# A change to a kernel

A Trainium2 kernel in raw Bass. Each change is traced through the code before it is run; then its result is given, and at the end why.

## The inputs

From the reference program:

~~~python
kernel_name = 'mk_prb_d1_jaxref_r4_de8ee5'
~~~

The reference program's inputs, by name, type and shape:

~~~text
L0_attn_X: float32 [8, 512, 256]
L0_attn_Wq: float32 [16, 256, 128]
L0_attn_bq: float32 [16, 128]
L0_attn_Wk: float32 [16, 256, 128]
L0_attn_bk: float32 [16, 128]
L0_attn_Wv: float32 [16, 256, 64]
L0_attn_bv: float32 [16, 64]
L0_attn_Wo: float32 [1024, 256]
L0_attn_bo: float32 [256]
L0_attn_gamma: float32 [256]
L0_attn_beta: float32 [256]
L0_attn_lam: float32 []
L0_ffn_switch_w: float32 [256, 8]
L0_ffn_switch_b: float32 [8]
L0_ffn_w1: float32 [8, 256, 1024]
L0_ffn_b1: float32 [8, 1024]
L0_ffn_w2: float32 [8, 1024, 256]
L0_ffn_b2: float32 [8, 256]
~~~

## The kernel

This version passes the check below. Parts that the changes do not touch are left out, as marked.

~~~python
from contextlib import ExitStack
import concourse.bass as bass
from concourse import mybir
F32 = mybir.dt.float32
F32R = mybir.dt.float32r
I32 = mybir.dt.int32
U32 = mybir.dt.uint32
ALU = mybir.AluOpType
ACT = mybir.ActivationFunctionType
AXX = mybir.AxisListType.X
P, LOG_P = 128, 7
B, S, E = 8, 512, 256
H, D = 16, 64
T = B * S
NT = T // P
KT = E // P
# ... lines 17 to 28 left out
QT = S // P
# ... lines 30 to 33 left out
C_ID, C_UP, C_T = 0, P, 2 * P
# ... lines 35 to 37 left out
SC = SLOTS // P
M_HIGH, M_UNIT = P, P + 48
M_PAIR = M_UNIT + NT
MARKS = M_PAIR + NE * PAIR_TILES
def width(n):
    return FS if n < PAIR_TILES else 1
MOMENT_STEPS, RECIPROCAL_STEP = 9, 5
def moments_first(nc, step, stats, mom):
    v = nc.vector
    mean, dif, ve, rec = (mom[:, k, :] for k in (0, 2, 3, 4))
    v.tensor_tensor(mean, stats[:, :, 1], stats[:, :, 4], ALU.add)
    v.tensor_tensor(dif, stats[:, :, 1], stats[:, :, 4], ALU.subtract)
    step(v.tensor_tensor(ve, stats[:, :, 2], stats[:, :, 5], ALU.add))
    v.tensor_scalar(mean, mean, 0.5, None, ALU.mult)
    v.tensor_scalar(dif, dif, 0.5, None, ALU.mult)
    step(v.tensor_scalar(ve, ve, 1.0 / E, EPS, ALU.mult, ALU.add))
    step(v.tensor_tensor(dif, dif, dif, ALU.mult))
    step(v.tensor_tensor(ve, ve, dif, ALU.add))
    step(v.reciprocal(rec, ve))
def moments_second(nc, dve, step, mom, s_root, roots):
    v = nc.vector
    rstd, dif, ve, root = (mom[:, k, :] for k in (1, 2, 3, 5))
    dve.wait_ge(s_root, roots)
    step(v.tensor_tensor(dif, root, root, ALU.mult))
    step(v.tensor_tensor(dif, dif, ve, ALU.mult))
    step(v.tensor_scalar(dif, dif, -0.5, 1.5, ALU.mult, ALU.add))
    step(v.tensor_tensor(rstd, root, dif, ALU.mult))
GROUP = 2 * P
GROUPS = T // GROUP
# ... lines 67 to 72 stand in the diff
ROUTE_FROM = 452
ROUTE_OPS = (1,) * 8 + (0, 0, 2, 1) + (2,) * 8 + (1,) * 6 + (2,) * 2 + (1,) * 5
ONE_HOTS_FROM = 480
POOL_HOTS = 20
def front_stage(nc, ins, wp_d, xn_d, oW_d, oP_d, consts, slot_u, prob, tile_expert, token, ahead, s_ost):
    with ExitStack() as ctx:
        def sb(name, shape, dt=F32):
            return ctx.enter_context(nc.sbuf_tensor(name, shape, dt))
        def ps(name, shape):
            return ctx.enter_context(nc.psum_tensor(name, shape, F32))
        def sem(name):
            return ctx.enter_context(nc.semaphore(name))
        def then(first, second):
            with ExitStack() as early:
                was = [early.enter_context(nc.sbuf_tensor(*x)) for x in first]
            return was, [ctx.enter_context(nc.sbuf_tensor(*x)) for x in second]
        tne = [P, NT, NE]
        with ExitStack() as early:
            xl = [early.enter_context(nc.sbuf_tensor(f"xl{b}", [P, KT, S], F32R)) for b in (1, 0)][::-1]
            xn = early.enter_context(nc.sbuf_tensor("xn", [P, 2, S], F32))
        with ExitStack() as early:
            _, exr, oh, inc, exc, ones, col, den, line, column, column_u, high_hot, low_hot, marks, plan = (
                early.enter_context(nc.sbuf_tensor(name, shape, U32 if name == "column_u" else F32))
                for name, shape in (
                    ("xl_last", [P, KT, S]), ("ex_r", tne), ("oh", tne), ("inc", [P, NE, NT]), ("exc", [P, NE, NT]),
                    ("ones", [P, P]), ("col", [P, NT]), ("den", [P, NT]), ("line", [P, NT]), ("column", [P, NT]),
                    ("column_u", [P, NT]), ("high_hot", [P, NT, SC]), ("low_hot", [P, NT, P]),
                    ("marks", [P, MARKS]), ("plan", [P, 14 * NE])))
        sb("x_home", [P, 2, T])
# ... lines 102 to 134 left out
        p_tr, p_pv = ps("p_tr", [P, QT, P]), ps("p_pv", [P, S])
# ... lines 136 to 147 left out
        s_wvhi, s_wvlo = sem("w_vhi"), sem("w_vlo")
# ... lines 149 to 156 left out
        s_proj, s_hi, s_lo, s_vp, s_v = sem("a_proj"), sem("a_hi"), sem("a_lo"), sem("a_vp"), sem("a_v")
# ... lines 158 to 161 left out
        ident = consts[:, C_ID:C_ID + P]
# ... lines 163 to 189 left out
        def weights(j, part, what, u, k):
            o = (0 if what == "q" else KT * 2 * P) + k * 2 * P + u * P
            return w[j][:, part, o:o + P]
        def x_part(batch, part, k, a, b):
            if part == 0:
                return xh[batch % 2][:, k, a:b]
            return xl[batch % 2][:, k, a:b]
        def wv_of(pair, part, of=wv):
            return of[pair // 2 % 2][:, part, :, pair % 2 * P:(pair % 2 + 1) * P]
        def unit_of(pair):
            return (0, 1) if pair == 0 else (pair + 1,) if pair + 1 < NPAIRS else ()
        def with_logits(n):
            return n // 2 % QT == 0
        def v_banks(n):
            own = bank_of(n, "v")
            if n == 0:
                return [(p_tr[:, :, :].rearrange("p k s -> p (k s)"), 0), (p_pv[:, :], 0)]
            return [(own[:, :], 0), (p_pv[:, :], 0)] if with_logits(n) else [(own[:, :], 0), (own[:, :], 2 * P)]
        def raw_x(n):
            a = n % PER_BATCH * GROUP
            return xn[:, :, a:a + GROUP]
        def bank_of_x(n):
            return pX[min(n, PER_BATCH)]
        def group_at(pair):
            if pair % PAIRS in X_PAIRS and batch_of(pair) + 1 < B:
                return PER_BATCH * (batch_of(pair) + 1) + X_PAIRS.index(pair % PAIRS)
            return None
        def normed(n):
            return 2 * n + 2 - PER_BATCH if n >= PER_BATCH else n + 1
# ... lines 219 to 228 stand in the diff
                        queue.dma_start(qs[j][u][part * D:(part + 1) * D, m, :].bitcast(F32),
                                        a[:, part, :].bitcast(F32)).then_inc(s_dup[j][u], 16)
                else:
                    for half in range(2):
                        queue.dma_start(ks[j][u][half * D:(half + 1) * D, m, :, :].bitcast(F32),
                                        a[:, :, :].bitcast(F32)).then_inc(s_dup[j][u], 16)
        block = ctx.enter_context(nc.Block())
        @block.sync
        def _(sp):
            def load_x(n):
                if n >= PER_BATCH and n % PER_BATCH == 0:
                    sp.wait_ge(s_xst, 16 * n)
                    sp.wait_ge(s_xtr, n)
                sp.dma_start(raw_x(n), x_v[n]).then_inc(s_x[n], 16)
            def load_raw(pair):
                if pair >= 2:
                    sp.wait_ge(s_wqlo, 2 * (pair - 2) + 2)
                sp.dma_start(raw[pair % 2][:, :], ins["w_attn"][pair, :, 0:WQK]).then_inc(s_raw[pair % 2], 16)
            def load_raw_v(pair):
                if pair >= 4:
                    sp.wait_ge(s_vp, 2 * (pair // 2 - 2) + 2)
                    sp.wait_ge(s_wst[pair % 2], 32 * ((pair - 4) // 2 + 1))
                sp.dma_start(wv_of(pair, 1, wv_raw),
                             ins["w_attn"][pair, :, WQK:WPAIR].rearrange("p (k d) -> p k d", d=P)
                             ).then_inc(s_rawv[pair % 2], 16)
            def store_w(pair):
                j = pair % 2
                sp.wait_ge(s_wvlo, pair + 1)
                sp.dma_start(wp_d[pair, :, :, WQK:WPAIR].rearrange("p a (k d) -> p a k d", d=P),
# ... lines 258 to 268 left out
                sp.wait_ge(s_vp, 2 * (it - 2) + 2)
                for c in range(2):
                    if it < QT + 2:
                        sp.wait_ge(s_wst[c], 32 * (it - 1))
                    sp.dma_start(wv[a][:, :, :, c * P:(c + 1) * P].bitcast(F32),
                                 wp_d[(2 * it + c) % PAIRS, :, :, WQK:WPAIR].rearrange("p a (k d) -> p a k d", d=P)
                                 ).then_inc(s_wv[a], 16)
            def spread(u, what, pair):
                n = 4 * pair + 2 * u + (what == "k")
                sp.wait_ge(s_lo, n + 1)
                spread_by(sp, u, what, pair)
            def store_o(pair):
                batch = batch_of(pair)
                sp.wait_ge(s_o, pair + 1)
                h, a, b = pair % PAIRS, batch * S, (batch + 1) * S
                if whole(pair):
                    sp.dma_start(oW_d[h, :, a:b], oT_whole).then_inc(s_ost, 16)
                else:
                    sp.dma_start(oP_d[h - WHOLE, :, :, a:b], oT[:, :, :].bitcast(F32)).then_inc(s_ost, 16)
            load_x(0)
            load_x(1)
            sp.dma_start(consts[:, :], ins["consts"]).then_inc(s_const, 16)
            load_raw(0)
            sp.dma_start(bias[:, :, :], ins["attn_bias"]).then_inc(s_bias, 16)
            sp.dma_start(lam[:, :], ins["lam"]).then_inc(s_bias, 16)
            load_raw_v(0)
            load_raw(1)
            load_raw_v(1)
            sp.dma_start(sw[:, :, :], ins["sw"]).then_inc(s_sw, 16)
# ... lines 298 to 310 stand in the diff
                if pair == NPAIRS - PAIRS:
                    sp.wait_ge(s_proj, 4 * pair)
                    sp.wait_ge(s_vp, pair)
                    sp.wait_ge(s_xst, 16 * GROUPS)
                    sp.dma_start(marks[:, :], ins["marks"]).then_inc(s_marks, 16)
                if pair + 1 < NPAIRS:
                    for what in "qk":
                        spread(0, what, pair + 1)
                if pair >= 2:
                    store_o(pair - 2)
                if pair % 2 == 0 and QT <= pair // 2 + 2 < ITERS:
                    load_wv(pair // 2 + 2)
                if pair + 3 < PAIRS:
                    load_raw(pair + 3)
                if pair + 1 < NPAIRS:
                    spread(1, "q", pair + 1)
                if pair + 4 < PAIRS:
                    load_raw_v(pair + 4)
                if pair + 2 < PAIRS:
                    store_w(pair + 2)
                if pair + 1 < NPAIRS:
                    spread(1, "k", pair + 1)
                if PAIRS <= pair + 3 < NPAIRS:
                    load_w(pair + 3)
                if pair % PAIRS == X_PAIRS[1] + 1 and batch_of(pair) + 2 < B:
                    for n in range(PER_BATCH):
                        load_x(PER_BATCH * (batch_of(pair) + 2) + n)
            sp.wait_ge(s_route, 1)
            sp.wait_ge(s_proj, 4 * NPAIRS)
# ... lines 340 to 348 left out
        def _(pool):
            def low_v(pair):
                pool.wait_ge(s_wvhi, pair + 1)
                nc.gpsimd.tensor_tensor(wv_of(pair, 1), wv_of(pair, 1, wv_raw), wv_of(pair, 0).bitcast(F32),
                                        ALU.subtract).then_inc(s_wvlo, 1)
            def store_xn(n):
                if n < PER_BATCH:
                    pool.wait_ge(s_xn, normed(n))
                pool.wait_ge(s_xnd, normed(n))
                pool.dma_start(xn_v[n], raw_x(n)).then_inc(s_xst, 16)
            def low_qk(pair, half):
                pool.wait_ge(s_wqhi, 2 * pair + half + 1)
                j, a, b = pair % 2, half * HALF, (half + 1) * HALF
                nc.gpsimd.tensor_tensor(w[j][:, 1, a:b], raw[j][:, a:b], w[j][:, 0, a:b].bitcast(F32),
                                        ALU.subtract).then_inc(s_wqlo, 1)
            for e in range(NE):
                last_op = nc.gpsimd.memset(weight[:, e:e + 1], float(NE - e))
            last_op.then_inc(s_ones, 1)
            low_qk(0, 0)
            low_qk(0, 1)
            for n in range(PER_BATCH):
                store_xn(n)
            low_v(0)
            pool.wait_ge(s_swhi, 1)
            nc.gpsimd.tensor_tensor(wv[0][:, 1, :, 2 * P:WVC], sw[:, :, :], wv[0][:, 0, :, 2 * P:WVC].bitcast(F32),
                                    ALU.subtract).then_inc(s_swlo, 1)
            low_qk(1, 0)
            low_qk(1, 1)
            low_v(1)
            for g in range(STEPS):
                pair, st = g // TPP, g % TPP
                pool.wait_ge(s_rec, g + 1)
                e2 = ex[:, g % EX, 1, :]
# ... lines 382 to 388 stand in the diff
                if pair + 2 < PAIRS:
                    if st == 3:
                        low_qk(pair + 2, 0)
                    if st == 5:
                        low_qk(pair + 2, 1)
                if st == X_STEP and group_at(pair):
                    store_xn(group_at(pair))
                if g == ONES_STEP:
                    pool.wait_ge(s_proj, 4 * (pair + 1))
                    pool.wait_ge(s_xst, 16 * GROUPS)
                    nc.gpsimd.memset(ones[:, :], 1.0).then_inc(s_ones, 1)
                if 0 <= g - ONE_HOTS_FROM < POOL_HOTS:
                    if g == ONE_HOTS_FROM:
                        pool.wait_ge(s_slots, 1)
                        pool.wait_ge(s_marks, 16)
                    one_hot(nc.gpsimd, g - ONE_HOTS_FROM, s_hot)
                if g == STEPS - 4:
                    pool.wait_ge(s_token, 1)
                    pool.wait_ge(s_xst, 16 * GROUPS)
                    ahead.gather(pool, 0, 0)
                if g == STEPS - 3:
                    ahead.gather(pool, 0, 1)
            for s in range(FS):
                ahead.gather(pool, 1, s)
        @block.scalar
        def _(act):
            def high_v(pair):
                act.wait_ge(s_rawv[pair % 2], 16 * (pair // 2 + 1))
                nc.scalar.copy(wv_of(pair, 0), wv_of(pair, 1, wv_raw)).then_inc(s_wvhi, 1)
# ... lines 418 to 446 left out
                u, j = int(what[1]), pair % 2
                act.wait_ge(s_proj, n + 1)
                if pair >= 1:
                    act.wait_ge(s_dup[1 - j][u], 16 * DUPS * ((pair - 1) // 2 + 1))
                if n == 0:
                    act.wait_ge(s_bq, 1)
                b = bias[:, pair % PAIRS, bias_of[what[0]] + u:bias_of[what[0]] + u + 1]
                nc.scalar.activation(parts[what[0]][u][:, 0, :], bank_of(pair, what)[:, :],
                                     ACT.Identity, bias=b).then_inc(s_hi, 1)
            def copy_pT(g):
                pair, st = g // TPP, g % TPP
                act.wait_ge(s_tr, g + 1)
                if st == 0 and pair >= 2:
                    act.wait_ge(s_pv, pair - 1)
                qt = st % QT
                nc.scalar.copy(pT[pair % 2][st // QT][:, :, qt * P:(qt + 1) * P], p_tr[:, :, :]).then_inc(s_pT, 1)
            def copy_o(pair):
                act.wait_ge(s_pv, pair + 1)
                if pair >= 1:
                    act.wait_ge(s_ost, 16 * pair)
                if whole(pair):
                    nc.scalar.copy(oT_whole, p_pv[:, :]).then_inc(s_o, 1)
                else:
                    nc.scalar.copy(oT[:, 0, :], p_pv[:, :]).then_inc(s_ohi, 1)
            root()
            for n in range(PER_BATCH):
                normalise(n)
            scale_q(0)
            high_qk(0, 0)
            for n in range(PER_BATCH):
                x_high(n)
            high_qk(0, 1)
# ... lines 479 to 485 stand in the diff
            high_part(0, "q1")
            high_part(0, "k1")
            scale_q(1)
            high_qk(1, 0)
            high_qk(1, 1)
            high_v(1)
            for g in range(STEPS):
                pair, st = g // TPP, g % TPP
                if st == 2 and pair >= 2:
                    copy_o(pair - 2)
                what = AT_STEP.get(st - 1)
                if what and pair + 1 < NPAIRS:
                    high_part(pair + 1, what)
                if st == X_STEP + 1 and group_at(pair):
                    x_high(group_at(pair))
                if g >= LAG:
                    copy_pT(g - LAG)
                for m in range(2):
                    act.wait_ge(s_max, g + 1)
                    if m == 0 and g >= EX:
                        act.wait_ge(s_comb, g - EX + 1)
                    nc.scalar.activation(ex[:, g % EX, m, :], p_score[g % 2][:, m, :], ACT.Exp,
                                         bias=nmax[:, g % 2, m:m + 1],
                                         accum_out=rsum[:, g % 4, m:m + 1]).then_inc(s_exp, 1)
# ... lines 510 to 516 stand in the diff
                if pair + 2 < PAIRS:
                    if st == 1:
                        scale_q(pair + 2)
                    if st == 2:
                        high_qk(pair + 2, 0)
                    if st == 4:
                        high_qk(pair + 2, 1)
            def w1_high(n):
                act.wait_ge(ahead.landed["w1"][n], 16)
                for k in range(KT):
                    nc.scalar.copy(ahead.tiles["w1p"][n][:, 0, k, :], ahead.tiles["w1"][n][:, k, :]
                                   ).then_inc(ahead.s_w1hi, 1)
                    yield
            first, second = w1_high(0), w1_high(1)
            copy_pT(STEPS - 4)
            act.wait_ge(s_table, 1)
            act.wait_ge(s_route, 1)
            next(first)
            copy_pT(STEPS - 3)
            next(first)
            copy_o(NPAIRS - 2)
            copy_pT(STEPS - 2)
            act.wait_ge(ahead.s_tr, 1)
            nc.scalar.copy(ahead.xsp[0][:, 0, :, :], ahead.p_x[0][:, :, :]).then_inc(ahead.s_xhi, 1)
            copy_pT(STEPS - 1)
            next(second)
            next(second)
            nc.scalar.activation(ahead.warm[:, :], consts[:, 0:4], ACT.Gelu_apprx_tanh)
        @block.vector
        def _(dve):
# ... lines 547 to 626 left out
            def routing():
# ... lines 628 to 675 left out
                count = inc[:, :, NT - 1:NT]
                dve.wait_ge(s_marks, 16)
                eu, ep = [P, NE, NT], [P, NE, PAIR_TILES]
                step(vec.tensor_tensor(units_of, count.to_broadcast(eu),
# ... lines 680 to 685 left out
                step(vec.tensor_tensor(pairs_of, count.to_broadcast(ep),
# ... lines 687 to 772 left out
            def low_part(pair, what):
# ... lines 774 to 777 left out
                vec.scalar_tensor_tensor(out=parts[what[0]][u][:, 1, :], in0=bank_of(pair, what)[:, :], scalar=b,
                                         in1=parts[what[0]][u][:, 0, :].bitcast(F32),
                                         op0=ALU.add, op1=ALU.subtract).then_inc(s_lo, 1)
# ... lines 781 to 824 left out
            for g in range(STEPS):
# ... lines 826 to 864 left out
                for _ in range(ROUTE_OPS[g - ROUTE_FROM] if 0 <= g - ROUTE_FROM < len(ROUTE_OPS) else 0):
                    next(route_on)
            assert next(route_on, "over") == "over"
            for g in range(STEPS - 2, STEPS):
                reciprocals(g)
            combine(STEPS - 2)
            combine(STEPS - 1)
            def w1_low(n):
                for k in range(KT):
                    dve.wait_ge(ahead.s_w1hi, KT * n + k + 1)
                    w1p = ahead.tiles["w1p"][n]
                    vec.tensor_tensor(w1p[:, 1, k, :], ahead.tiles["w1"][n][:, k, :], w1p[:, 0, k, :].bitcast(F32),
                                      ALU.subtract).then_inc(ahead.s_w1lo, 1)
            w1_low(0)
            low_o(NPAIRS - 2)
            dve.wait_ge(ahead.s_xhi, 1)
            vec.tensor_tensor(ahead.xsp[0][:, 1, :, :], ahead.p_x[0][:, :, :], ahead.xsp[0][:, 0, :, :].bitcast(F32),
                              ALU.subtract).then_inc(ahead.s_xlo, 1)
            w1_low(1)
        @block.tensor
        def _(pe):
            def transpose_x(n):
                if n < PER_BATCH:
                    pe.wait_ge(s_xn, normed(n))
                else:
                    pe.wait_ge(s_o, group_pair(n) - 1)
                pe.wait_ge(s_xnd, normed(n))
                for k in range(KT):
                    for s in range(2):
                        last_op = nc.tensor.transpose(bank_of_x(n)[:, k, s * P:(s + 1) * P],
                                                      raw_x(n)[:, s, k * P:(k + 1) * P], ident)
# ... lines 896 to 901 stand in the diff
                pe.wait_ge(s_rd, ONEHOT)
                nc.tensor.matmul(pR, upper, oh[:, :, :], start=True, stop=True)
                nc.tensor.matmul(pC, ones[:, :], oh[:, :, :], start=True, stop=True).then_inc(s_rank, 1)
            def project(pair, what):
                n = 4 * pair + ORDER.index(what)
                j, u, batch = pair % 2, int(what[1]), batch_of(pair)
                bank = bank_of(pair, what)
                if what == "q0":
                    if pair >= 1:
                        pe.wait_ge(s_lo, 4 * pair - 1)
                    if pair == RANK_PAIR + 2:
                        pe.wait_ge(s_rd, ONEHOT + 3)
                    if pair < PAIRS:
                        pe.wait_ge(s_wqlo, 2 * pair + 1)
                    else:
                        pe.wait_ge(s_w[j], 16 * ((pair - PAIRS) // 2 + 1))
                    pe.wait_ge(s_xlo, PER_BATCH * (batch + 1))
                elif what == "k0":
                    if pair >= 1:
                        pe.wait_ge(s_lo, 4 * pair)
                    if pair < PAIRS:
                        pe.wait_ge(s_wqlo, 2 * pair + 2)
                elif what == "q1":
                    pe.wait_ge(s_lo, 4 * pair + 2)
                elif pair >= 1:
                    pe.wait_ge(s_v, pair + 1)
                else:
                    pe.wait_ge(s_lo, 1)
                for k in range(KT):
# ... lines 931 to 934 left out
            def values(n):
                it, half = n // 2, n % 2
                batch, columns = batch_of(2 * it), WVC if with_logits(n) else 2 * P
                if n >= 1:
                    pe.wait_ge(s_lo, 4 * n + 1)
# ... lines 940 to 969 left out
            def transposes(g):
# ... lines 971 to 975 left out
                for k in range(QT):
                    last_op = nc.tensor.transpose(p_tr[:, k, :], pm[:, g % 4, k * P:(k + 1) * P], ident)
# ... lines 978 to 985 left out
                    if pair >= 1:
                        pe.wait_ge(s_o, pair)
                    if group_at(pair + 1):
                        pe.wait_ge(s_xlo, group_at(pair + 1) + 1)
                for k in key_tiles:
                    for u in range(2):
                        c = j * P + u * D
                        last_op = nc.tensor.matmul(p_pv[u * D:(u + 1) * D, :], v[it % 2][:, k, c:c + D],
                                                   pT[j][u][:, k, :], start=(k == 0), stop=(k == QT - 1))
                if key_tiles[-1] == QT - 1:
                    last_op.then_inc(ahead.s_last_pv if pair == NPAIRS - 1 else s_pv, 1)
            def find_tokens(quarter):
                if quarter == 0:
                    pe.wait_ge(s_lo, 4 * NPAIRS)
                    pe.wait_ge(s_v, NPAIRS)
                    pe.wait_ge(s_hot, POOL_HOTS)
                    pe.wait_ge(s_hot_dve, NT - POOL_HOTS)
                for c in range(NT // 4 * quarter, NT // 4 * (quarter + 1)):
                    last_op = nc.tensor.matmul(p_token, low_hot_of(c), high_hot[:, c, :],
                                               start=(c == 0), stop=(c == NT - 1))
                if quarter == 3:
                    last_op.then_inc(s_table, 1)
            def first_transposes():
                pe.wait_ge(s_token, 1)
                pe.wait_ge(ahead.landed["xs"][0], 16 * FS)
                for k in range(KT):
                    for s in range(FS):
                        last_op = nc.tensor.transpose(ahead.p_x[0][:, k, s * P:(s + 1) * P],
# ... lines 1014 to 1021 stand in the diff
                pair, st = g // TPP, g % TPP
                scores(g)
                if g >= LAG:
                    transposes(g - LAG)
                if st == PV_FIRST and 1 <= pair < NPAIRS - 1:
                    times_v(pair - 1, (0, 1))
                if st == PV_LAST and pair >= 2:
                    times_v(pair - 2, (2, 3))
                if pair == NPAIRS - 1 and st in FIND_AT:
                    find_tokens(FIND_AT.index(st))
                if g == RANK_STEP:
                    ranks()
                if st in AT_STEP and pair + 1 < NPAIRS:
                    project(pair + 1, AT_STEP[st])
                if g == 1:
                    values(0)
                if st == V_STEP and pair + 1 < NPAIRS:
                    values(pair + 1)
                if st == X_STEP and group_at(pair):
                    transpose_x(group_at(pair))
            transposes(STEPS - 4)
            times_v(NPAIRS - 2, (0, 1))
            transposes(STEPS - 3)
            times_v(NPAIRS - 2, (2, 3))
            transposes(STEPS - 2)
            first_transposes()
            transposes(STEPS - 1)
            times_v(NPAIRS - 1, range(QT))
class Ahead:
    def __init__(self, nc, ins, xn_d, tile_expert, token, oT, warm, sem):
# ... lines 1052 to 1059 left out
        with ExitStack() as early:
            def two(name, shape, dt=F32):
                return [early.enter_context(nc.sbuf_tensor(f"{name}_{j}", shape, dt)) for j in range(2)]
# ... lines 1063 to 1068 left out
        with ExitStack() as early:
            for bank in range(6):
                early.enter_context(nc.psum_tensor(f"bank{bank}", [P, S], F32))
            self.p_x = [early.enter_context(nc.psum_tensor(f"p_x{j}", [P, KT, FFN_TILE], F32)) for j in range(2)]
# ... lines 1073 to 1086 left out
def ffn_and_output_stage(nc, ins, ys_d, oW_d, oP_d, consts, tile_expert, slot_u, prob, ahead, s_oT, out):
    with ExitStack() as ctx:
        def sb(name, shape, dt=F32):
            return ctx.enter_context(nc.sbuf_tensor(name, shape, dt))
        def ps(name, shape):
            return ctx.enter_context(nc.psum_tensor(name, shape, F32))
        def sem(name):
            return ctx.enter_context(nc.semaphore(name))
# ... lines 1095 to 1101 left out
        def then(first, second):
            with ExitStack() as early:
                was = [early.enter_context(nc.sbuf_tensor(*x)) for x in first]
            return was, [ctx.enter_context(nc.sbuf_tensor(*x)) for x in second]
# ... lines 1106 to 1152 left out
        ident = consts[:, C_ID:C_ID + P]
# ... lines 1154 to 1169 left out
        class Turn:
            def __init__(self, n, j, half, exact):
                self.n, self.j, self.half, self.exact = n, j, half, exact
                self.half_next = half + 1 if j == 1 else half
                self.half_before = half - 1 if j == 0 else half
                self.fs, self.fs_next, self.fs_before = (width(n + d) if exact else FS for d in (0, 1, -1))
            def after(self, k):
                return self.n >= k if self.exact else True
            def first(self):
                return self.exact and self.n == 0
            def x_in_middle(self):
                return self.exact and self.has(1) and (self.n == 0 or self.fs_next == 1)
            def second(self):
                return self.exact and self.n == 1
            def has(self, k):
                return self.n + k < FFN_TILES if self.exact else True
# ... lines 1186 to 1201 left out
        def _(sp):
            def body(t):
                n, j = t.n, t.j
                if t.has(2):
# ... lines 1206 to 1208 left out
                if t.has(1):
# ... lines 1210 to 1213 left out
                if t.has(2):
# ... lines 1215 to 1218 left out
                if t.has(1):
                    ahead.load(sp, 1 - j, "b2", e1)
                if t.exact and n == 1:
# ... lines 1222 to 1224 left out
            def store(n, j, fs):
                sp.wait_ge(s_yb, n + 1)
                if fs == 1:
# ... lines 1228 to 1231 left out
                                 ).then_inc(s_st[j], 16)
            x_v = ins["x"].rearrange("(n s p) e -> n p s e", s=2, p=P)
            out_v = out.rearrange("(n s p) e -> n p s e", s=2, p=P)
            oW_v = oW_d.rearrange("h p t -> p h t")
            oP_v = oP_d.rearrange("h p c t -> p c h t")
            def load_x(n):
                if n >= R:
                    sp.wait_ge(s_out, 2 * (n - R) + 2)
                sp.dma_start(x[n % R][:, :, :], x_v[n]).then_inc(s_x[n % R], 16)
            def load_whole(n):
                if n >= 2:
                    sp.wait_ge(s_ohi, n - 1)
                    sp.wait_ge(s_olo, n - 1)
                sp.dma_start(of[n % 2][:, :, :], oW_v[:, :, n * G:(n + 1) * G]).then_inc(s_of[n % 2], 16)
            def load_parts(n):
                op_free(sp, n)
                for c in range(2):
                    sp.dma_start(op[n % OPS][:, c, WHOLE:PAIRS, :].bitcast(F32), oP_v[:, c, :, n * G:(n + 1) * G]
                                 ).then_inc(s_op[n % OPS], 16)
            def first_of_output():
                sp.dma_start(wo[:, :, :], ins["wo"]).then_inc(s_wo, 16)
                sp.dma_start(rows[:, :, :], ins["out_rows"]).then_inc(s_rows_in, 16)
                sp.wait_ge(s_oT, 16 * B * PAIRS)
                for n in range(R):
                    load_x(n)
            def first_o():
                sp.wait_ge(s_w1lo, KT * FFN_TILES)
                load_whole(0)
# ... lines 1260 to 1267 stand in the diff
                sp.wait_ge(s_out, 2 * n + 2)
                sp.dma_start(out_v[n], acc[n % R][:, :, :]).then_inc(s_ost[n % R], 16)
            for n in range(GROUPS):
                if n + OPS < GROUPS:
                    load_whole(n + OPS)
                    load_parts(n + OPS)
                if n >= 2:
                    store_out(n - 2)
                    if n - 2 + R < GROUPS:
                        load_x(n - 2 + R)
            store_out(GROUPS - 2)
            store_out(GROUPS - 1)
            for r in range(R):
                sp.wait_ge(s_ost[r], 16 * (GROUPS // R))
            sp.wait_ge(s_st[0], 16 * (LOOPED // 2 + 1))
            sp.wait_ge(s_st[1], 16 * (LOOPED // 2))
        @block.gpsimd
        def _(pool):
            nc.gpsimd.memset(ones[:, :], 1.0).then_inc(s_ones, 1)
            nc.gpsimd.memset(bo_rows[:, :], 0.0).then_inc(s_ones, 1)
            def gather(n):
                pool.wait_ge(s_tr, n - 1)
                for s in range(width(n)):
                    ahead.gather(pool, n, s)
            for n in range(FFN_TILES):
                if n + 2 < FFN_TILES:
                    gather(n + 2)
                if n == 0:
# ... lines 1296 to 1325 left out
        def _(act):
            def x_high(n, j, fresh, fs):
# ... lines 1328 to 1330 left out
                nc.scalar.copy(xsp[j][:, 0, :, 0:fs * P], p_x[j][:, :, 0:fs * P]).then_inc(s_xhi, 1)
            def body(t):
# ... lines 1333 to 1336 left out
                for g in range(HG):
# ... lines 1338 to 1340 left out
                    for c in range(2):
                        f = 2 * g + c
                        nc.scalar.activation(h[:, g, c, 0:t.fs * P], p_h[g % 2][:, c, 0:t.fs * P], ACT.Gelu_apprx_tanh,
                                             bias=b1[j][:, f:f + 1]).then_inc(s_gelu, 1)
                    act.wait_ge(s_gelu, n * FT + 2 * g + 2)
                    nc.scalar.copy(hp[j][:, 0, 2 * g:2 * g + 2, 0:t.fs * P], h[:, g, :, 0:t.fs * P]).then_inc(s_hhi, 1)
                    if g == X_AT and t.x_in_middle():
                        x_high(n + 1, 1 - j, t.first(), t.fs_next)
                    if g == X_AT and not t.has(1):
                        act.wait_ge(s_w2[j], 16 * (t.half + 1))
                        nc.scalar.copy(w2p[j][:, 0, 0:HALF_F, :], w2[j][:, 0:HALF_F, :]).then_inc(s_w2hi, 1)
                if t.has(1) and not t.x_in_middle():
                    x_high(n + 1, 1 - j, not t.after(1), t.fs_next)
                if not t.has(1):
# ... lines 1355 to 1358 left out
                if t.exact and n == 1:
# ... lines 1360 to 1400 left out
        def _(dve):
            v = nc.vector
            def x_low(n, j, fs):
                dve.wait_ge(s_xhi, n + 1)
                v.tensor_tensor(xsp[j][:, 1, :, 0:fs * P], p_x[j][:, :, 0:fs * P],
                                xsp[j][:, 0, :, 0:fs * P].bitcast(F32), ALU.subtract).then_inc(s_xlo, 1)
            def w1_high(n, j, half, k, fresh):
                if k == 0:
                    dve.wait_ge(s_w1[j], 16 * (half + 1))
                    if not fresh:
                        dve.wait_ge(s_h, HG * (n - 1))
                v.tensor_copy(w1p[j][:, 0, k, :], w1[j][:, k, :]).then_inc(s_w1hi, 1)
            def w1_low(n, j, k):
                dve.wait_ge(s_w1hi, KT * n + k + 1)
                v.tensor_tensor(w1p[j][:, 1, k, :], w1[j][:, k, :], w1p[j][:, 0, k, :].bitcast(F32),
                                ALU.subtract).then_inc(s_w1lo, 1)
            def add_b2(n, j, half, fresh, fs):
                dve.wait_ge(s_y, n + 1)
                dve.wait_ge(s_b2[j], 16 * (half + 1))
                if not fresh:
                    dve.wait_ge(s_st[j], 16 * half)
                v.tensor_tensor(y[j][:, 0:fs, :], p_y[j][:, 0:fs, :],
                                b2[j][:, :].unsqueeze(1).to_broadcast([P, fs, E]), ALU.add).then_inc(s_yb, 1)
            def body(t):
                n, j = t.n, t.j
                if t.first():
                    dve.wait_ge(s_w2[0], 16)
                    v.tensor_copy(w2p[0][:, 0, :, :], w2[0][:, :, :]).then_inc(s_w2hi, 1)
                    dve.wait_ge(s_w2hi, 1)
                    v.tensor_tensor(w2p[0][:, 1, :, :], w2[0][:, :, :], w2p[0][:, 0, :, :].bitcast(F32), ALU.subtract
                                    ).then_inc(s_w2lo, 1)
                if t.second():
                    for k in range(KT):
# ... lines 1434 to 1439 stand in the diff
                        dve.wait_ge(s_y, n - 1)
                    v.tensor_tensor(hp[j][:, 1, 2 * g:2 * g + 2, 0:t.fs * P], h[:, g, :, 0:t.fs * P],
                                    hp[j][:, 0, 2 * g:2 * g + 2, 0:t.fs * P].bitcast(F32), ALU.subtract
                                    ).then_inc(s_hlo, 1)
# ... lines 1444 to 1452 stand in the diff
                if not t.has(1):
                    dve.wait_ge(s_w2hi_rest, 1)
                    v.tensor_tensor(w2p[j][:, 1, HALF_F:FT, :], w2[j][:, HALF_F:FT, :],
                                    w2p[j][:, 0, HALF_F:FT, :].bitcast(F32), ALU.subtract).then_inc(s_w2lo_dve, 1)
                if t.exact and n == 1:
                    dve.wait_ge(ahead.s_last_hi, 1)
                    v.tensor_tensor(ahead.oT[:, 1, :], ahead.p_last[:, :], ahead.oT[:, 0, :].bitcast(F32), ALU.subtract
                                    ).then_inc(ahead.s_last_lo, 1)
                if t.after(1):
                    add_b2(n - 1, 1 - j, t.half_before, not t.after(3), t.fs_before)
            assert HG == 2 * KT
            def output_weights(n):
                half = PAIRS // 2
                if n == WO_FROM:
                    dve.wait_ge(s_rows_in, 16)
                    v.tensor_scalar(rows[:, 1:3, :], rows[:, 1:3, :], OUT_SCALE, None, ALU.mult).then_inc(s_scaled, 1)
                    dve.wait_ge(s_wo, 16)
                    v.tensor_reduce(wo_mean[:, 0:half], wo[:, 0:half, :], AXX, ALU.add).then_inc(s_mean, 1)
                    v.tensor_reduce(bo_mean[:, :], rows[:, 0, :], AXX, ALU.add).then_inc(s_mean, 1)
                elif n == WO_FROM + 1:
                    v.tensor_reduce(wo_mean[:, half:PAIRS], wo[:, half:PAIRS, :], AXX, ALU.add).then_inc(s_mean, 1)
                    dve.wait_ge(s_mean, 3)
                    v.tensor_scalar(wo_mean[:, :], wo_mean[:, :], 1.0 / E, None, ALU.mult).then_inc(s_mean, 1)
                    v.tensor_scalar(bo_mean[:, :], bo_mean[:, :], 1.0 / E, None, ALU.mult).then_inc(s_mean, 1)
                    dve.wait_ge(s_mean, 5)
                    v.tensor_scalar(rows[:, 0, :], rows[:, 0, :], bo_mean[:, 0:1], None, ALU.subtract
                                    ).then_inc(s_centred, 1)
                elif n in (WO_FROM + 2, WO_FROM + 3):
                    a = half * (n - WO_FROM - 2)
# ... lines 1482 to 1559 left out
        def _(pe):
            def transposes(n, j, half, fresh, fs):
                pe.wait_ge(s_xs[j], 16 * FS * (half + 1) if fs == FS else 16 * (PAIR_TILES // 2 * (FS - 1) + half + 1))
                if not fresh:
                    pe.wait_ge(s_xlo, n - 1)
                for k in range(KT):
                    for s in range(fs):
                        last_op = nc.tensor.transpose(p_x[j][:, k, s * P:(s + 1) * P],
                                                      xs[j][s][:, k * P:(k + 1) * P], ident)
                last_op.then_inc(s_tr, 1)
            def hidden(t):
# ... lines 1571 to 1573 left out
                for g in range(HG):
                    if t.after(1) or g >= 2:
                        pe.wait_ge(s_gelu, (n * HG + g - 1) * 2)
                    for f in range(2 * g, 2 * g + 2):
                        for k in range(KT):
                            for c, (a, b) in enumerate(THREE):
                                last_op = nc.tensor.matmul(
                                    p_h[g % 2][:, f % 2, 0:t.fs * P], w1p[j][:, a, k, f * P:(f + 1) * P],
                                    xsp[j][:, b, k, 0:t.fs * P],
                                    start=(k == 0 and c == 0), stop=(k == KT - 1 and c == 2))
                    last_op.then_inc(s_h, 1)
                    if g == X_AT and t.x_in_middle():
                        transposes(n + 1, 1 - j, t.half_next, t.first(), t.fs_next)
            def outputs(n, j, fresh, fs, last=False):
# ... lines 1588 to 1591 left out
                for s in range(fs):
# ... lines 1593 to 1600 left out
            def body(t):
                hidden(t)
                if t.has(1) and not t.x_in_middle():
                    transposes(t.n + 1, 1 - t.j, t.half_next, not t.after(1), t.fs_next)
# ... lines 1605 to 1624 left out
def build(nc, ins, out):
# ... lines 1626 to 1630 left out
    with ExitStack() as ctx:
        def sb(name, shape, dt=F32):
            return ctx.enter_context(nc.sbuf_tensor(name, shape, dt))
# ... lines 1634 to 1689 left out
~~~

## The check

Each version is built for the chip and then run in the instruction-level simulator with its race detector on. The run must end, and the outputs must be finite and agree with the reference within bounds. A version can fail by a data race, a semaphore race, a deadlock, NaN or inf, wrong values, a read of memory that it has not written, or a refusal by the build. The simulator fills memory that was never written with NaN and refuses most reads of bytes that still belong to an earlier tile. The race detector takes semaphore waits and drains, with what follows from them, as order. Queue order serves between TensorE's matmuls and transposes, except in the row-tile case below; on another engine it does not order a compute instruction's write after an earlier compute instruction's read, whatever the distance. It also counts as data races, when nothing orders them, two engines on one PSUM bank and 32-partition quadrant, reads included; two matmuls from different row tiles of one tiling mode into one bank and quadrant; and two Pool instructions in which different Q7 cores both read or both write the same 16 partitions, the cores being counted from each operand's start partition. A wait on an engine's compute instruction covers its earlier compute instructions. Most reads of SBUF or PSUM bytes last written under another tensor's name are refused, padding included.

## Change 1, to the kernel above

~~~diff
--- before.py
+++ after.py
@@ -67,6 +67,7 @@
 PER_BATCH = S // GROUP
 X_PAIRS, X_STEP = (3, 5), 3
 MAGIC, NEWTON = 1597463007.0, 3
+WARM = (12, 8)
 LATER_STEPS = QT + 7 + 3 * NEWTON
 EX = 3
 WVC = 2 * P + NE
@@ -219,10 +220,10 @@
         x_v = ins["x"].rearrange("(n s p) e -> n p s e", s=2, p=P)
         xn_v = xn_d.rearrange("(n s p) e -> n p s e", s=2, p=P)
         HALF = KT * 2 * P
-        def spread_by(queue, u, what, pair):
+        def spread_by(queue, u, what, pair, maps=range(2)):
             j = pair % 2
             src = parts[what][u]
-            for m in range(2):
+            for m in maps:
                 a = src[m * D:(m + 1) * D]
                 if what == "q":
                     for part in range(2):
@@ -298,13 +299,15 @@
             sp.dma_start(swb[:, :], ins["swb"]).then_inc(s_bv, 16)
             sp.dma_start(bv[:, :], ins["bv"]).then_inc(s_bv, 16)
             spread(0, "q", 0)
+            sp.wait_ge(s_lo, 2)
+            spread_by(sp, 0, "k", 0, (1,))
+            load_raw_v(2)
+            load_raw(2)
+            load_raw_v(3)
             for what in "qk":
                 spread(1, what, 0)
             for n in range(PER_BATCH, 2 * PER_BATCH):
                 load_x(n)
-            load_raw(2)
-            for pair in (2, 3):
-                load_raw_v(pair)
             store_w(0)
             store_w(1)
             for pair in range(NPAIRS):
@@ -382,7 +385,7 @@
                 if g == 0:
                     pool.wait_ge(s_lam, 1)
                 nc.gpsimd.tensor_scalar(e2, e2, rrec[:, g % 4, 1:2], lam[:, 0:1], ALU.mult, ALU.mult).then_inc(s_e2, 1)
-                if g == 1:
+                if g == 4:
                     low_v(2)
                 if st == 6 and pair + 3 < PAIRS:
                     low_v(pair + 3)
@@ -479,7 +482,7 @@
             high_part(0, "q0")
             high_part(0, "k0")
             act.wait_ge(s_lo, 2)
-            spread_by(act, 0, "k", 0)
+            spread_by(act, 0, "k", 0, (0,))
             high_v(0)
             act.wait_ge(s_sw, 16)
             nc.scalar.copy(wv[0][:, 0, :, 2 * P:WVC], sw[:, :, :]).then_inc(s_swhi, 1)
@@ -510,7 +513,7 @@
                 if g == EXP_STEP:
                     act.wait_ge(s_rd, SHIFTED)
                     nc.scalar.activation(exr[:, :, :], lg[:, :, :], ACT.Exp).then_inc(s_re, 1)
-                if g == 0:
+                if g == 3:
                     high_v(2)
                 if st == 5 and pair + 3 < PAIRS:
                     high_v(pair + 3)
@@ -896,6 +899,9 @@
                 last_op.then_inc(s_xtr, 1)
             def group_pair(n):
                 return PAIRS * (n // PER_BATCH - 1) + X_PAIRS[n % PER_BATCH]
+            def keep_warm(count):
+                for _ in range(count):
+                    nc.tensor.transpose(p_tr[:, 0, :], ident, ident)
             def ranks():
                 pe.wait_ge(s_ones, 2)
                 pe.wait_ge(s_lo, 4 * (RANK_PAIR + 1) + 3)
@@ -1014,8 +1020,10 @@
                                                       ahead.tiles["xs"][0][s][:, k * P:(k + 1) * P], ident)
                 last_op.then_inc(ahead.s_tr, 1)
             pe.wait_ge(s_const, 16)
+            keep_warm(WARM[0])
             for n in range(PER_BATCH):
                 transpose_x(n)
+            keep_warm(WARM[1])
             for what in ORDER:
                 project(0, what)
             for g in range(STEPS):
@@ -1260,8 +1268,8 @@
                 load_whole(1)
                 load_parts(0)
             turns(body, before_last=first_o)(sp)
+            load_parts(1)
             load_parts(2)
-            load_parts(1)
             load_whole(2)
             store(FFN_TILES - 1, 0, 1)
             def store_out(n):
@@ -1434,6 +1442,10 @@
                         w1_high(2, 0, 1, k, False)
                     for k in range(KT):
                         w1_low(2, 0, k)
+                early = t.has(1) and t.exact and t.fs == 1
+                if early:
+                    for k in range(KT):
+                        w1_high(n + 1, 1 - j, t.half_next, k, False)
                 for g in range(HG):
                     dve.wait_ge(s_hhi, n * HG + g + 1)
                     if g == 0 and t.after(2):
@@ -1444,9 +1456,9 @@
                     if g == X_AT and t.x_in_middle():
                         x_low(n + 1, 1 - j, t.fs_next)
                     if t.has(1) and not t.first() and not t.second():
-                        if g < KT:
+                        if g < KT and not early:
                             w1_high(n + 1, 1 - j, t.half_next, g, not t.after(1))
-                        else:
+                        if g >= KT:
                             w1_low(n + 1, 1 - j, g - KT)
                 if t.has(1) and not t.x_in_middle():
                     x_low(n + 1, 1 - j, t.fs_next)
~~~

### Trace

1. The hunks in order.
- `WARM = (12, 8)`: a constant.
- `spread_by` gains `maps`, which selects the partition halves of `parts`.
- SP prologue: `k0` map 1 of pair 0 is now sent from SP. `load_raw_v(2)`, `load_raw(2)` and `load_raw_v(3)` move ahead of `spread(1, what, 0)` and `load_x`. These touch `ks`, `s_dup[0][0]`, `wv_raw`, `raw[0]`, `s_rawv` and `s_raw[0]`.
- Pool: `low_v(2)` moves from g=1 to g=4.
- ACT: its `k0` spread shrinks to map 0, and `high_v(2)` moves from g=0 to g=3.
- PE: `keep_warm` adds 12 + 8 transposes into `p_tr[:, 0, :]`.
- FFN SP: `load_parts(1)` now precedes `load_parts(2)`.
- FFN DVE: the `early` branch places both `w1_high` calls of tile n+1 ahead of the g loop.

2. Split `k0` spread. The old ACT call ran m=0 and m=1 with two halves each, 4 DMAs. Now ACT issues 2 and SP issues 2. The destinations `ks[..][half*D:..., m, ...]` differ in m, so nothing overlaps. The total on `s_dup[0][0]` is unchanged: 4 for q and 4 for k, each +16. SP executes `sp.wait_ge(s_lo, 2)`, the same guard that `spread` uses for k0 (n=1, wait 2). The low part of k0 reads the high part before that increment, so both parts exist. The printed wait on `s_dup`, ACT's in `high_part` before it overwrites `parts`, is `16 * DUPS * (...)`, a full total. The wait inside `scores` is left out. The two queues already shared this semaphore, since q went from SP and k from ACT.

3. Does `load_raw(2)` deadlock SP? It waits `s_wqlo >= 2*(2-2)+2 = 2`. Pool gives these with `low_qk(0, 0)` and `low_qk(0, 1)`, which need ACT's `high_qk(0, 0)` and `high_qk(0, 1)`. Both come before ACT's `high_part(0, "q0")`, and `s_lo >= 2` has already been met by then. Nothing there needs `spread(1, ...)`. It closes, and `raw[0]` is protected by the same wait as before. `load_raw_v(2)` and `(3)` take no wait (pair < 4) and write half 1 of `wv_raw` (pair//2%2 = 1), while pairs 0 and 1 use half 0. The storage placement of `wv_raw` is left out.

4. Can `high_v(0)`'s wait be met by the wrong DMA? ACT waits `s_rawv[0] >= 16`. `load_raw_v(0)` and `load_raw_v(2)` both add 16 to it. Formerly the second was behind `s_lo >= 4`, hence behind ACT's `high_part(0, "k1")`, which follows `high_v(0)`. Now it is behind only `s_lo >= 2`, which ACT also waits for before `high_v(0)`. Nothing printed orders the second load after that wait. The Trainium skill's DMA page warns that two in-flight DMAs on one semaphore can fill each other's count. On silicon this is a real weakness.

5. Would the detector count it? Pair 1/3 before the change gives evidence of how it counts. Before the change `load_raw_v(3)` followed `s_lo >= 4`, `s_xst >= 32`, `s_xtr >= 2` and `s_wqlo >= 2`. ACT's `high_v(1)` follows `high_part(0, "k1")`, `scale_q(1)` and `high_qk(1, 1)`. No printed increment among those four waits comes after `high_v(1)`, so its wait `s_rawv[1] >= 16` already faced loads 1 and 3, both issued by SP. That version passed, which suggests the check takes completion counts of one issuing queue in issue order. A left-out DVE wait could explain it otherwise. The suspicion stays possible, but is not established.

6. Delayed `high_v(2)` and `low_v(2)`. ACT at g=3 waits `s_rawv[0] >= 32`. Pool at g=4 waits `s_wvhi >= 3`, having already waited `s_rec >= 5`, which needs ACT's g=4 exponentials, after g=3. `high_v(3)` at g=5 and `low_v(3)` at g=6 keep the order. SP's `store_w(2)` at pair 0 waits `s_wvlo >= 3`, reached at g=4. The next SP item, `spread(1, "k", 1)`, serves pair 1. Pool's g=4 needs only pair-0 scores, so no cycle forms. `values(2)` is issued in pair 1, at `V_STEP`, long after.

7. `keep_warm`. `ident` lies in `consts`, and `pe.wait_ge(s_const, 16)` precedes. The transpose is fp32 [128,128] into fp32 PSUM, as in `transposes`. Are there readers of `p_tr` at that time? `copy_pT` waits `s_tr`, and the V evacuation of `v_banks(0)` follows `values(0)` at g=1. Both come after later PE writes in queue order, full-height tiles. The second call runs while ACT and DVE read `pX[0]` and `pX[1]`. Is `p_tr` one of these? The definition of `pX` is left out. `pX[2]` waits on `s_o`, which fits `p_pv`; nothing printed ties `p_tr` to `pX`.

8. `load_parts` swap. `load_parts(1)` now runs `op_free(sp, 1)` before `op_free(sp, 2)`. The body of `op_free` is left out. Both calls still precede `load_whole(2)` and the last `store`, so no wait moves across those. Printed lines show separate semaphores `s_op[n % OPS]`. If `op_free(1)` leaned on waits made by `op_free(2)`, a race would follow, but that cannot be read here.

9. `early` in the FFN. It needs exact, `has(1)` and `fs == 1`, so n >= `PAIR_TILES`. For tile n, `w1_high(n+1, 1-j, half_next, k, False)` waits at k=0 for `s_w1[1-j]` and `s_h >= HG*n`. The latter says `hidden(n-1)`, the last user of `w1p[1-j]`, is complete. It also covers DVE's own earlier reads in `w1_low(n-1)`, because `hidden(n-1)` consumed them. `hidden(n-1)` needs no DVE work of body n.

10. Counts and last trip. With KT=2 and HG=4, early emits k=0 and k=1. The loop then skips them at g=0,1 and runs `w1_low` for k=0,1 at g=2,3, waiting `KT*(n+1)+k+1`. Increments stay 2 per tile. At the last tile `has(1)` is false, so early is false. At n=`PAIR_TILES`-1, `fs` is FS and the old path runs. In looped turns `exact` is false. The source load for n+1 was already needed by g=0 of body n; its SP guards are partly left out, but the previous users of `w1[1-j]` finished with `w1_low(n-1)`, in body n-2. Closed on the printed lines.

11. Weighing. Spread split, delayed V work and early weights close. The riskiest access is `load_raw_v(2)` incrementing `s_rawv[0]` beside `high_v(0)`'s wait. Pair 1/3 in the passing code had the same relation on one SP queue, so a report is less likely than not. Next come the unseen `pX` and `op_free`. The forecast is a pass, with a semaphore race as the main alternative.

Verdict before the run: it passes the check (chance of passing: 66 in 100).

### Result

The version failed with a semaphore race.

~~~text
SemaphoreRace: SP (I-72) increments semaphore 150:w_rawv0 from 16 to 32 and is not ordered after Activation (I-3011)'s wait for it >= 16, which can be met by SP (I-58) (incremented it to 16) and also by this update: on hardware the wait may pass after either.
~~~

## Why change 1 failed

Another version passed the same check. Against the failing version:

~~~diff
--- before.py
+++ after.py
@@ -301,11 +301,13 @@
             spread(0, "q", 0)
             sp.wait_ge(s_lo, 2)
             spread_by(sp, 0, "k", 0, (1,))
+            sp.wait_ge(s_wvhi, 1)
             load_raw_v(2)
             load_raw(2)
-            load_raw_v(3)
             for what in "qk":
                 spread(1, what, 0)
+            sp.wait_ge(s_wvhi, 2)
+            load_raw_v(3)
             for n in range(PER_BATCH, 2 * PER_BATCH):
                 load_x(n)
             store_w(0)
@@ -479,19 +481,19 @@
             for n in range(PER_BATCH):
                 x_high(n)
             high_qk(0, 1)
+            high_v(0)
             high_part(0, "q0")
             high_part(0, "k0")
             act.wait_ge(s_lo, 2)
             spread_by(act, 0, "k", 0, (0,))
-            high_v(0)
             act.wait_ge(s_sw, 16)
             nc.scalar.copy(wv[0][:, 0, :, 2 * P:WVC], sw[:, :, :]).then_inc(s_swhi, 1)
             high_part(0, "q1")
             high_part(0, "k1")
+            high_v(1)
             scale_q(1)
             high_qk(1, 0)
             high_qk(1, 1)
-            high_v(1)
             for g in range(STEPS):
                 pair, st = g // TPP, g % TPP
                 if st == 2 and pair >= 2:
~~~

The message names semaphore `w_rawv0`, which is `s_rawv[0]`. `load_raw_v(0)` raises it to 16 and `load_raw_v(2)` raises it to 32. The only printed ACT wait on it for 16 is that of `high_v(0)`: `act.wait_ge(s_rawv[pair % 2], 16 * (pair // 2 + 1))`, which is 16 for pair 0.

The change puts `load_raw_v(2)` behind `sp.wait_ge(s_lo, 2)` only. That count follows ACT's `high_part(0, "k0")`, but ACT reaches `high_v(0)` after it, so nothing orders the second load after the wait. In the first kernel `load_raw_v(2)` came after `spread(1, what, 0)`, whose waits are `s_lo` 3 and 4. Those counts need `high_part(0, "q1")` and `high_part(0, "k1")`, which ACT issues after `high_v(0)`.

The repair's `sp.wait_ge(s_wvhi, 1)` makes the second increment follow the copy in `high_v(0)`, hence its wait. This is a cure. Moving `high_v(0)` ahead of `high_part(0, "k0")` also supplies order for this pair, since `s_lo` 2 then follows `high_v(0)`'s wait by the same reasoning; the run does not separate the two edits. `sp.wait_ge(s_wvhi, 2)` does the same for pairs 1 and 3.

The rule comes from the message: an increment that could also meet a wait must be ordered after it, or after the increments that the wait counted. The Trainium skill's DMA page says two DMAs in flight on one semaphore can fill each other's count, so on a chip ACT could copy `wv_raw` before load 0 has fully landed (not run).

The trace in hindsight. Step 4 found the fault: "Nothing printed orders the second load after that wait." Step 5 then argued it away, saying the passing pair 1/3 "suggests the check takes completion counts of one issuing queue in issue order". That rule was inferred from a pass, and it contradicts the DMA page, which says completion is not FIFO per issuing engine. The message refutes it directly, since both increments of `w_rawv0` are by SP.

The printed code already showed the difference the change made to pair 0/2. Before, `spread(1, what, 0)` stood ahead of `load_raw_v(2)`; after, only `s_lo` 2 did. That lost order should have decided the forecast.

For pair 1/3 the printed lines do not show what ordered load 3 after `high_v(1)`'s wait or after load 1's increment in the first kernel, so its pass gave no license to excuse pair 0/2. Step 11 repeated the same inference in calling a report "less likely than not". The second `sp.wait_ge(s_wvhi, 2)` gives pair 1/3 an explicit order in the repaired version.

To carry over. When a DMA that increments a shared semaphore is hoisted above other waits, check that its issue is still ordered after every earlier wait on that semaphore that its increment could meet, or after the increments which that wait counts. Issue from the same queue does not supply that order.
